# A change to a kernel

A Trainium2 kernel in Tile for eight cores. Each change is traced through the code before it is run; then its result is given, and at the end why.

## The inputs

From the reference program:

~~~python
kernel_name = 'mk_recurrent_d1_jaxref_r2_4894c2'
_drawn_inputs = setup_float32
def setup_float32(seed: int=0):
    np.random.seed(seed)
    _w = jnp.asarray
    def _L0_attn_setup():
        import jax, jax.numpy as jnp
        import numpy as np
        LN_EPS = 1e-05
        key = jax.random.key(0)
        ks = jax.random.split(key, 5)
        B, S, E, H = (4, 512, 512, 16)
        sd = E ** (-0.5)
        return {'x': jax.random.normal(ks[0], (B, S, E), jnp.float32), 'Wq': jax.random.normal(ks[1], (E, E), jnp.float32) * sd, 'Wk': jax.random.normal(ks[2], (E, E), jnp.float32) * sd, 'Wv': jax.random.normal(ks[3], (E, E), jnp.float32) * sd, 'bias_table': jax.random.normal(ks[4], (2 * S - 1, H), jnp.float32) * 0.02, 'ln_gamma': jnp.ones((E,), jnp.float32), 'ln_beta': jnp.zeros((E,), jnp.float32)}
    _L0_attn_in = _L0_attn_setup()
    def _L0_ffn_setup():
        import jax, jax.numpy as jnp
        import numpy as np
        import math
        BETA = 0.9
        THRESHOLD = 1.0
        NUM_STEPS = 5
        ALPHA = 2.0
        @jax.custom_vjp
        def spike_fn(u):
            return (u > 0).astype(u.dtype)
        def _spike_fwd(u):
            return (spike_fn(u), u)
        def _spike_bwd(u, g):
            s = jnp.pi / 2.0 * ALPHA * u
            return (g * (ALPHA / 2.0) / (1.0 + s * s),)
        spike_fn.defvjp(_spike_fwd, _spike_bwd)
        key = jax.random.key(0)
        k1, k2, k3 = jax.random.split(key, 3)
        n_embd = 512
        x = jax.random.normal(k1, (4, 1024, n_embd), dtype=jnp.float32)
        W_fc = jax.random.normal(k2, (4 * n_embd, n_embd), dtype=jnp.float32) / math.sqrt(n_embd)
        W_proj = jax.random.normal(k3, (n_embd, 4 * n_embd), dtype=jnp.float32) / math.sqrt(4 * n_embd)
        return {'x': x, 'W_fc': W_fc, 'W_proj': W_proj}
    _L0_ffn_in = _L0_ffn_setup()
    _d = {'L0_attn_x': _L0_attn_in['x'], 'L0_attn_Wq': _L0_attn_in['Wq'], 'L0_attn_Wk': _L0_attn_in['Wk'], 'L0_attn_Wv': _L0_attn_in['Wv'], 'L0_attn_bias_table': _L0_attn_in['bias_table'], 'L0_attn_ln_gamma': _L0_attn_in['ln_gamma'], 'L0_attn_ln_beta': _L0_attn_in['ln_beta'], 'L0_ffn_W_fc': _L0_ffn_in['W_fc'], 'L0_ffn_W_proj': _L0_ffn_in['W_proj']}
    _x0 = _d['L0_attn_x']
    _d['L0_attn_x'] = jax.random.normal(jax.random.fold_in(jax.random.key(0), 1), (8, 1024, 512), dtype=_x0.dtype)
    del _x0
    return _d
def setup_float32(seed=0):
    import zlib
    import numpy as np
    out = dict(_drawn_inputs(seed))
    spreads = {'L0_attn_ln_gamma': (1.0, 0.2), 'L0_attn_ln_beta': (0.0, 0.1)}
    factors = {'L0_attn_Wq': 6.036, 'L0_attn_Wk': 5.863}
    for name, (base, spread) in spreads.items():
        noise = np.random.default_rng([zlib.crc32(name.encode()), seed]).standard_normal(out[name].shape)
        drawn = base * np.exp(spread * noise) if base else spread * noise
        out[name] = jnp.asarray(drawn.astype(out[name].dtype))
    for name, factor in factors.items():
        out[name] = (out[name] * factor).astype(out[name].dtype)
    return out
def setup_inputs():
    return {k: jnp.asarray(v).astype(jnp.bfloat16) for k, v in setup_float32(0).items()}
~~~

## The kernel

This version passes the check below.

~~~python
import contextlib
import numpy as np
import concourse.bass as bass
import concourse.tile as tile
from concourse import mybir
from concourse.masks import make_identity
BF = mybir.dt.bfloat16
F32 = mybir.dt.float32
I32 = mybir.dt.int32
U16 = mybir.dt.uint16
AF = mybir.ActivationFunctionType
ALU = mybir.AluOpType
PSUM = bass.MemoryType.PSUM
DRAM = bass.MemoryType.DRAM
S, E, H, D, F = 1024, 512, 16, 32, 2048
NB, EK, FT = 8, 4, 16
SCALE = E ** -0.5
LN_EPS = 1e-5
SHIFT = 4.0
SUM_LO, SUM_HI = 1e-30, 1e30
XW = 1152
TABW = 1280
MESH = ("core_a", "core_b", "hbm")
def input_shard_spec():
    return {
        "L0_attn_x": (MESH, None, None),
        "L0_attn_Wq": (("core_a", "core_b"), "hbm"),
        "L0_attn_Wk": (("core_a", "core_b"), "hbm"),
        "L0_attn_Wv": (("core_a", "core_b"), "hbm"),
        "L0_ffn_W_fc": (MESH, None),
        "L0_ffn_W_proj": (None, MESH),
    }
def _spike_count(y):
    mem = np.float32(0.0)
    count = 0
    for _ in range(5):
        reset = np.float32(1.0) if mem - np.float32(1.0) > 0 else np.float32(0.0)
        mem = np.float32(np.float32(np.float32(0.9) * mem) + y) - reset
        count += int(mem - np.float32(1.0) > 0)
    return count
def _spike_thresholds():
    found = []
    for k in range(1, 6):
        lo, hi = np.float32(0.0), np.float32(2.0)
        while np.nextafter(lo, hi) < hi:
            mid = np.float32((lo + hi) / np.float32(2.0))
            if _spike_count(mid) >= k:
                hi = mid
            else:
                lo = mid
        found.append(float(lo))
    return found
def kernel(tc, ins, outs):
    nc = tc.nc
    out = outs[0]
    x_in = ins["L0_attn_x"]
    groups = [list(range(8))]
    thresholds = _spike_thresholds()
    levels = [(k / 5.0) / (1.0 + np.exp(-k / 5.0)) for k in range(1, 6)]
    with contextlib.ExitStack() as stack:
        pool = lambda name, bufs, **kw: stack.enter_context(tc.tile_pool(name=name, bufs=bufs, **kw))
        const = pool("const", 1)
        small = pool("small", 8)
        work = pool("work", 2)
        ppool = pool("p", 25)
        xtoep = pool("xtoep", 2)
        gat = pool("gat", 2)
        dram = pool("dram", 1, space=DRAM)
        sc_pool = pool("sc", 3, space=PSUM)
        misc_pool = pool("misc", 2, space=PSUM)
        def misc(shape, dt=F32):
            return misc_pool.tile(shape, dt, name="misc", tag="misc")
        x_sb = const.tile([128, NB, E], BF, name="x_sb")
        wsh = ppool.tile([128, 3, 256], BF, name="wsh", tag="p")
        for i, nm in enumerate("kqv"):
            nc.scalar.dma_start(out=wsh[:, i, :], in_=ins["L0_attn_W" + nm][:, :])
        for t in range(NB):
            nc.sync.dma_start(out=x_sb[:, t, :], in_=x_in[0, t * 128:(t + 1) * 128, :])
        tab = work.tile([128, 8, H], BF, name="tab", tag="tab", bufs=1)
        rows = 2 * 512 - 1
        nc.scalar.dma_start(out=tab[:, 0:7, :], in_=ins["L0_attn_bias_table"][0:896, :].rearrange("(a p) h -> p a h", p=128))
        nc.scalar.dma_start(out=tab[0:127, 7, :], in_=ins["L0_attn_bias_table"][896:rows, :])
        fsh = ppool.tile([128, 2, 512], BF, name="fsh", tag="p")
        nc.scalar.dma_start(out=fsh[:], in_=ins["L0_ffn_W_fc"][:, :].rearrange("(i p) c -> p i c", p=128))
        psh = ppool.tile([128, 4, 256], BF, name="psh", tag="p")
        nc.scalar.dma_start(out=psh[:], in_=ins["L0_ffn_W_proj"][:, :].rearrange("(a p) c -> p a c", p=128))
        gamma = const.tile([128, E], BF, name="gamma")
        beta = const.tile([128, E], BF, name="beta")
        for t, nm in ((gamma, "gamma"), (beta, "beta")):
            nc.scalar.dma_start(out=t[:], in_=ins["L0_attn_ln_" + nm][:].unsqueeze(0).broadcast_to([128, E]))
        ident = const.tile([128, 128], BF, name="ident")
        make_identity(nc, ident[:])
        flip = const.tile([128, 128], BF, name="flip")
        nc.vector.tensor_copy(flip[:], ident[:, ::-1])
        negone = const.tile([128, 128], BF, name="negone")
        nc.vector.memset(negone[:], -1.0)
        blk = const.tile([128, 128], BF, name="blk")
        nc.vector.memset(blk[:], 0.0)
        for j in range(4):
            nc.vector.memset(blk[32 * j:32 * j + 32, 32 * j:32 * j + 32], 1.0)
        nexpo = const.tile([128, 1], F32, name="nexpo")
        nc.gpsimd.memset(nexpo[:], -0.5)
        onecol = const.tile([128, 1], BF, name="onecol")
        nc.vector.memset(onecol[:], 1.0)
        def gather(dst, src):
            with tc.collective(replica_groups=groups, shared_outs=[dst[:]], sems=1) as cc:
                (recv,) = cc.sems
                inc = cc.remote_dma_broadcast_einops(dst[:], src, remote_sem=recv, repeat="R p f -> S p R f")
                cc.wait_inc(recv, inc, acquire=[dst[:]])
        wq_all = gat.tile([128, 8, 768], BF, name="wq_all", tag="big")
        wmine = ppool.tile([128, 3, 2, 128], BF, name="wmine", tag="p")
        ps = misc([128, 3, 2, 128], BF)
        for i in range(3):
            for j in range(2):
                nc.tensor.transpose(ps[:, i, j, :], wsh[:, i, j * 128:(j + 1) * 128], ident[:])
        nc.vector.tensor_copy(wmine[:], ps[:])
        gather(wq_all, wmine[:].rearrange("p i j c -> p (i j c)"))
        wview = wq_all[:].rearrange("p (a b) (i j c) -> p a b i j c", b=2, i=3, j=2)
        def wqkv(nm, g, e):
            return wview[:, g, e // 2, "kqv".index(nm), e % 2, :]
        xnT = const.tile([128, EK, S], BF, name="xnT")
        xnR = [ppool.tile([128, 2, 512], BF, name="xnR", tag="p") for _ in range(EK)]
        def norm_stats(src):
            st = small.tile([128, 6], F32, name="st", tag="st")
            nc.vector.bn_stats(st[:], src)
            mv = small.tile([128, 2], F32, name="mv", tag="mv")
            nc.vector.bn_aggr(mv[:], st[:])
            rstd = small.tile([128, 1], F32, name="rstd", tag="rstd")
            nc.gpsimd.tensor_scalar(rstd[:], mv[:, 1:2], LN_EPS, None, op0=ALU.add)
            nc.gpsimd.tensor_tensor(rstd[:], rstd[:], nexpo[:], op=ALU.pow)
            return mv, rstd
        for t in range(NB):
            mv, rstd = norm_stats(x_sb[:, t, :])
            xn = work.tile([128, E], BF, name="xn", tag="xn")
            nc.vector.tensor_scalar(xn[:], x_sb[:, t, :], mv[:, 0:1], rstd[:], op0=ALU.subtract, op1=ALU.mult)
            ps = sc_pool.tile([128, EK, 128], F32, name="xr", tag="sc")
            for e in range(EK):
                nc.tensor.matmul(ps[:, e, :], xn[:, e * 128:(e + 1) * 128], flip[:], start=e == 0, stop=e == EK - 1)
            for e in range(EK):
                nc.scalar.copy(xnR[e][:, t // 4, (t % 4) * 128:(t % 4 + 1) * 128], ps[:, e, :])
            ps = misc([128, EK, 128], BF)
            for e in range(EK):
                nc.tensor.transpose(ps[:, e, :], xn[:, e * 128:(e + 1) * 128], ident[:])
            nc.scalar.copy(xnT[:, :, t * 128:(t + 1) * 128], ps[:])
        kT = const.tile([128, 4, S], BF, name="kT")
        qT = const.tile([128, 4, S], BF, name="qT")
        kvar = const.tile([128, 4], F32, name="kvar")
        SH = {}
        def proj_k(g):
            for c in range(2):
                ps = misc([128, 512])
                for e in range(EK):
                    nc.tensor.matmul(ps[:], wqkv("k", g, e), xnR[e][:, c, :], start=e == 0, stop=e == EK - 1)
                nc.vector.tensor_copy(kT[:, g, c * 512:(c + 1) * 512], ps[:])
            junk = ppool.tile([128, S], BF, name="ksq", tag="p")
            ss = small.tile([128, 1], F32, name="ss", tag="ss")
            nc.scalar.activation(junk[:], kT[:, g, :], AF.Square, accum_out=ss[:])
            ssb = small.tile([128, 1], BF, name="ssb", tag="ssb")
            nc.vector.tensor_copy(ssb[:], ss[:])
            ps = misc([128, 1])
            nc.tensor.matmul(ps[:], blk[:], ssb[:], start=True, stop=True)
            nc.vector.tensor_scalar(kvar[:, g:g + 1], ps[:], SHIFT * SHIFT / (D * S), None, op0=ALU.mult)
        def proj_q(g, hf):
            cols = slice(hf * 512, hf * 512 + 512)
            ps = misc([128, 512])
            for e in range(EK):
                nc.tensor.matmul(ps[:], wqkv("q", g, e), xnT[:, e, cols], start=e == 0, stop=e == EK - 1)
            nc.vector.tensor_copy(qT[:, g, cols], ps[:])
            qsq = work.tile([128, 512], BF, name="qsq", tag="qsq", bufs=1)
            nc.vector.tensor_tensor(qsq[:], qT[:, g, cols], qT[:, g, cols], op=ALU.mult)
            ps2 = misc([128, 512])
            nc.tensor.matmul(ps2[:], blk[:], qsq[:], start=True, stop=True)
            sh = work.tile([128, 512], U16, name="shift", tag="shift", bufs=5)
            SH[(g, hf)] = sh[:].bitcast(BF)
            msq = work.tile([128, 512], BF, name="msq", tag="msq", bufs=1)
            nc.vector.tensor_scalar(msq[:], ps2[:], kvar[:, g:g + 1], None, op0=ALU.mult)
            half = work.tile([128, 512], U16, name="half", tag="half", bufs=1)
            nc.vector.tensor_scalar(half[:], msq[:].bitcast(U16), 1, None, op0=ALU.logical_shift_right)
            nc.vector.tensor_scalar(sh[:], half[:], float(0x1FBD), None, op0=ALU.add)
        V1 = const.tile([128, NB, H, 34], BF, name="V1")
        nc.gpsimd.memset(V1[:, :, :, 32:33], 1.0)
        def proj_v(tb):
            ps = misc([128, 512])
            for e in range(EK):
                nc.tensor.matmul(ps[:].rearrange("p (a c) -> p a c", a=4), xnR[e][:, tb // 4, (tb % 4) * 128:(tb % 4 + 1) * 128],
                                 wview[:, :, e // 2, 2, e % 2, :], start=e == 0, stop=e == EK - 1)
            nc.vector.tensor_copy(V1[:, tb, :, 0:32], ps[:].rearrange("p (h d) -> p h d", d=32))
        VP = []
        def prefix_v():
            Vp = gat.tile([128, NB - 1, E], BF, name="Vp", tag="big")
            VP.append(Vp)
            acc = ppool.tile([128, E], F32, name="vacc", tag="p")
            for i in range(7):
                v = V1[:, i, :, 0:32]
                av = acc[:].rearrange("p (h d) -> p h d", d=32)
                if i == 0:
                    nc.gpsimd.tensor_copy(av, v)
                else:
                    nc.gpsimd.tensor_tensor(av, av, v, op=ALU.add)
                nc.gpsimd.tensor_copy(Vp[:, i, :], acc[:])
        tabd = dram.tile([H, TABW], BF, name="tabd")
        def table():
            ps = misc([128, 8, 128], BF)
            for a in range(8):
                n = 128 if a < 7 else 127
                nc.tensor.transpose(ps[0:H, a, 0:n], tab[0:n, a, :], ident[0:n, 0:n])
            tabT = work.tile([H, TABW], BF, name="tabT", tag="tabT", bufs=1)
            flat = ps[0:H].rearrange("p a c -> p (a c)")
            nc.vector.tensor_copy(tabT[:, 0:rows], flat[:, 0:rows])
            nc.vector.tensor_copy(tabT[:, rows:TABW], flat[:, rows - 1:rows].broadcast_to([H, TABW - rows]))
            nc.sync.dma_start(out=tabd[:], in_=tabT[:])
        wfcT = const.tile([128, 8, EK * 256], BF, name="wfcT")
        wpT = const.tile([128, 8, 2 * E], BF, name="wpT")
        def share_fc():
            mine = ppool.tile([128, EK, 2, 128], BF, name="fmine", tag="p")
            for i in range(2):
                ps = misc([128, EK, 128], BF)
                for e in range(EK):
                    nc.tensor.transpose(ps[:, e, :], fsh[:, i, e * 128:(e + 1) * 128], ident[:])
                nc.vector.tensor_copy(mine[:, :, i, :], ps[:])
            gather(wfcT, mine[:].rearrange("p e i c -> p (e i c)"))
        def share_proj():
            mine = ppool.tile([128, 2, 4, 128], BF, name="pmine", tag="p")
            for i in range(2):
                ps = misc([128, 4, 128], BF)
                for a in range(4):
                    nc.tensor.transpose(ps[:, a, :], psh[:, a, i * 128:(i + 1) * 128], ident[:])
                nc.vector.tensor_copy(mine[:, i, :, :], ps[:])
            gather(wpT, mine[:].rearrange("p i a c -> p (i a c)"))
        o_bias = const.tile([128, NB, E], BF, name="o_bias")
        o_sb = const.tile([128, NB, E], BF, name="o_sb")
        def bias_pair(pr):
            ps = misc([128, NB, 2, 32])
            for jj in range(2):
                h = pr * 2 + jj
                xt = xtoep.tile([128, XW], BF, name="xt", tag="xt")
                src = bass.AP(tabd.tensor, tabd.offset + h * TABW, [[1, 128], [1, XW]])
                nc.sync.dma_start(out=xt[:], in_=src)
                for dd in range(0, -8, -1):
                    nb = NB + dd
                    nc.tensor.matmul(ps[:, 0:nb, jj, :], xt[:, (dd + 7) * 128:(dd + 8) * 128], V1[:, -dd:NB, h, 0:32],
                                     start=dd == 0, stop=False)
                nc.tensor.matmul(ps[:, 1:NB, jj, :], xt[:, 1024:1152], VP[0][:, :, h * 32:h * 32 + 32], start=False, stop=True)
            nc.vector.tensor_copy(o_bias[:, :, pr * 64:pr * 64 + 64], ps[:].rearrange("p s j d -> p s (j d)"))
        P = {}
        def burst(u, tb):
            hf, g = divmod(u, 4)
            pp = [ppool.tile([128, 2, 512], BF, name="p", tag="p") for _ in range(2)]
            P[(u, tb)] = pp
            sc = [sc_pool.tile([128, 2, 512], F32, name="sc", tag="sc") for _ in range(2)]
            for j in range(4):
                r = slice(32 * j, 32 * j + 32)
                nc.tensor.matmul(sc[j // 2][:, j % 2, :], kT[r, g, tb * 128:(tb + 1) * 128], qT[r, g, hf * 512:hf * 512 + 512],
                                 start=True, stop=False, tile_position=(32 * j, 0))
            for j in range(4):
                r = slice(32 * j, 32 * j + 1)
                nc.tensor.matmul(sc[j // 2][:, j % 2, :], negone[r, :], SH[(g, hf)][r, :],
                                 start=False, stop=True, tile_position=(32 * j, 0))
            for i in range(2):
                nc.scalar.activation(pp[i][:], sc[i][:], AF.Exp, scale=SCALE)
        rsum = const.tile([128, 2, H, 4], F32, name="rsum")
        def pv(u, i):
            hf, g = divmod(u, 4)
            ps = misc([128, 2, 4, 33])
            for jj in range(2):
                h = g * 4 + 2 * i + jj
                for sb in range(4):
                    for tb in range(NB):
                        nc.tensor.matmul(ps[:, jj, sb, :], P[(u, tb)][i][:, jj, sb * 128:(sb + 1) * 128], V1[:, tb, h, 0:33],
                                         start=tb == 0, stop=tb == NB - 1)
            h0 = g * 4 + 2 * i
            rs = rsum[:, hf, h0:h0 + 2, :]
            nc.vector.tensor_copy(rs, ps[:, :, :, 32])
            rcp = small.tile([128, 2, 4], F32, name="rcp", tag="rcp")
            nc.vector.reciprocal(rcp[:], rs)
            rb = rcp[:].unsqueeze(3).broadcast_to([128, 2, 4, 32])
            sl = (slice(None), slice(hf * 4, hf * 4 + 4), slice(h0 * 32, h0 * 32 + 64))
            ov = o_sb[sl].rearrange("p s (j d) -> p j s d", j=2)
            bv = o_bias[sl].rearrange("p s (j d) -> p j s d", j=2)
            tmp = work.tile([128, 2, 4, 32], F32, name="tmp", tag="tmp")
            nc.vector.tensor_tensor(tmp[:], ps[:, :, :, 0:32], rb, op=ALU.mult)
            nc.gpsimd.tensor_tensor(ov, bv, tmp[:], op=ALU.add)
        hT = {}
        def fc(hf, ft):
            if ft % 2 == 0:
                hT[(hf, ft // 2)] = ppool.tile([128, 2, 512], BF, name="hT", tag="p")
            ps = misc([128, 512])
            for e in range(EK):
                nc.tensor.matmul(ps[:], wfcT[:, ft // 2, e * 256 + (ft % 2) * 128:e * 256 + (ft % 2) * 128 + 128],
                                 xnT[:, e, hf * 512:hf * 512 + 512], start=e == 0, stop=e == EK - 1)
            u = work.tile([128, 512], BF, name="u", tag="u")
            nc.vector.tensor_scalar(u[:], ps[:], 0.0, None, op0=ALU.max)
            nc.gpsimd.tensor_tensor(hT[(hf, ft // 2)][:, ft % 2, :], u[:], u[:], op=ALU.mult)
        G = {}
        def proj(hf, tt):
            ps = misc([128, 512])
            for ft in range(FT):
                nc.tensor.matmul(ps[:], hT[(hf, ft // 2)][:, ft % 2, tt * 128:(tt + 1) * 128],
                                 wpT[:, ft // 2, (ft % 2) * E:(ft % 2 + 1) * E], start=ft == 0, stop=ft == FT - 1)
            y = ppool.tile([128, 512], F32, name="y", tag="p")
            nc.vector.tensor_copy(y[:], ps[:])
            gt = work.tile([128, E], BF, name="g", tag="g", bufs=4)
            G[hf * 4 + tt] = gt
            nc.vector.tensor_scalar(gt[:], y[:], thresholds[0], float(levels[0]), op0=ALU.is_gt, op1=ALU.mult)
            for k in range(1, 5):
                lv = work.tile([128, 512], BF, name="lv", tag="lv")
                nc.vector.tensor_scalar(lv[:], y[:], thresholds[k], float(levels[k]), op0=ALU.is_gt, op1=ALU.mult)
                nc.vector.tensor_tensor(gt[:], gt[:], lv[:], op=ALU.max)
        def normed(sb):
            mv, rstd = norm_stats(o_sb[:, sb, :])
            z = work.tile([128, E], BF, name="z", tag="z", bufs=3)
            nc.vector.tensor_scalar(z[:], o_sb[:, sb, :], mv[:, 0:1], rstd[:], op0=ALU.subtract, op1=ALU.mult)
            nc.vector.tensor_tensor(z[:], z[:], gamma[:], op=ALU.mult)
            nc.vector.tensor_tensor(z[:], z[:], beta[:], op=ALU.add)
            return z
        def finish(sb, z):
            fin = gat.tile([128, E], BF, name="fin", tag="fin")
            every = gat.tile([128, 8, E], BF, name="every", tag="big")
            nc.vector.tensor_tensor(z[:], z[:], G[sb][:], op=ALU.mult)
            nc.vector.tensor_tensor(fin[:], z[:], x_sb[:, sb, :], op=ALU.add)
            gather(every, fin[:])
            nc.sync.dma_start(out=out[:, sb * 128:(sb + 1) * 128, :].rearrange("r p e -> p r e"), in_=every[:])
        def check_sums():
            ok = work.tile([128, 128], F32, name="ok", tag="ok", bufs=1)
            rs = rsum[:].rearrange("p a h s -> p (a h s)")
            nc.vector.tensor_scalar(ok[:], rs, SUM_LO, None, op0=ALU.is_ge)
            nc.vector.scalar_tensor_tensor(ok[:], rs, SUM_HI, ok[:], op0=ALU.is_le, op1=ALU.mult)
            low = small.tile([128, 1], BF, name="low", tag="low", bufs=1)
            nc.vector.tensor_reduce(low[:], ok[:], axis=mybir.AxisListType.X, op=ALU.min)
            ps = misc([1, 1])
            nc.tensor.matmul(ps[:], low[:], onecol[:], start=True, stop=True)
            flag = small.tile([1, 1], I32, name="flag", tag="flag", bufs=1)
            nc.vector.tensor_copy(flag[:], ps[:])
            return flag
        def true_max_attention():
            with tc.For_i(0, NB, 1) as sb:
                qs = work.tile([128, 4, 128], BF, name="qs", tag="qsq", bufs=1)
                nc.vector.tensor_copy(qs[:], qT[:, :, bass.ds(sb * 128, 128)])
                slots = [ppool.tile([128, 2, 512], BF, name="slow_p", tag="p") for _ in range(4)]
                for h in range(H):
                    g, j = divmod(h, 4)
                    r = slice(32 * j, 32 * j + 32)
                    sc = sc_pool.tile([128, 2, 512], F32, name="sc", tag="sc")
                    for c in range(2):
                        nc.tensor.matmul(sc[:, c, :], qs[r, g, :], kT[r, g, c * 512:(c + 1) * 512],
                                         start=True, stop=True, tile_position=(32 * j, 0))
                    mx = small.tile([128, 1], F32, name="mx", tag="mx")
                    nc.vector.tensor_reduce(mx[:], sc[:].rearrange("p a c -> p (a c)"), axis=mybir.AxisListType.X, op=ALU.max)
                    nc.vector.tensor_scalar(mx[:], mx[:], -SCALE, None, op0=ALU.mult)
                    p, pT = slots[h % 2], slots[2 + h % 2]
                    nc.scalar.activation(p[:], sc[:], AF.Exp, scale=SCALE, bias=mx[:])
                    for c in range(2):
                        ps = misc([128, 4, 128], BF)
                        for i in range(4):
                            nc.tensor.transpose(ps[:, i, :], p[:, c, i * 128:(i + 1) * 128], ident[:])
                        nc.vector.tensor_copy(pT[:, c, :], ps[:].rearrange("p i c -> p (i c)"))
                    ps = misc([128, 33])
                    for tb in range(NB):
                        nc.tensor.matmul(ps[:], pT[:, tb // 4, (tb % 4) * 128:(tb % 4 + 1) * 128], V1[:, tb, h, 0:33],
                                         start=tb == 0, stop=tb == NB - 1)
                    rc = small.tile([128, 1], F32, name="rc", tag="rc")
                    nc.vector.reciprocal(rc[:], ps[:, 32:33])
                    sl = (slice(None), bass.ds(sb, 1), slice(h * 32, h * 32 + 32))
                    nc.vector.scalar_tensor_tensor(o_sb[sl].rearrange("p s d -> p (s d)"), ps[:, 0:32], rc[:],
                                                   o_bias[sl].rearrange("p s d -> p (s d)"), op0=ALU.mult, op1=ALU.add)
        proj_k(0)
        proj_q(0, 0)
        table()
        share_fc()
        share_proj()
        filler = []
        def add(cost, fn, *a, by=99):
            filler.append((cost, fn, a, by))
        for tb in range(NB):
            add(1.05, proj_v, tb, by=1)
        add(2.5, proj_k, 1, by=1)
        add(1.3, proj_q, 1, 0, by=1)
        add(0.0, prefix_v, by=1)
        add(1.8, bias_pair, 0, by=1)
        add(1.8, bias_pair, 1, by=1)
        for g in range(2, 4):
            add(2.5, proj_k, g, by=g)
            add(1.3, proj_q, g, 0, by=g)
            add(1.8, bias_pair, 2 * g - 2, by=g)
            add(1.8, bias_pair, 2 * g - 1, by=g)
        add(1.3, proj_q, 0, 1, by=4)
        add(1.8, bias_pair, 6, by=4)
        add(1.8, bias_pair, 7, by=4)
        for g in range(1, 4):
            add(1.3, proj_q, g, 1, by=4 + g)
            for ft in range(g * 4 - 4, g * 4):
                add(1.05, fc, 0, ft)
        for ft in range(12, 16):
            add(1.05, fc, 0, ft)
        total = sum(f[0] for f in filler)
        credit = 0.0
        def emit(i=0):
            nonlocal credit
            c, fn, a, by = filler.pop(i)
            credit -= c
            fn(*a)
        for u in range(8):
            while any(f[3] <= u for f in filler):
                emit(next(i for i, f in enumerate(filler) if f[3] <= u))
            for tb in range(NB):
                burst(u, tb)
                if u > 0 and tb in (0, 1):
                    pv(u - 1, tb)
                credit += total / 64.0
                while filler and credit >= filler[0][0]:
                    emit()
        pv(7, 0)
        pv(7, 1)
        while filler:
            emit()
        flag = check_sums()
        proj(0, 0)
        good = nc.values_load(flag[0:1, 0:1], min_val=0, max_val=128)
        with tc.If(good < 128):
            true_max_attention()
        z = normed(0)
        for sb in range(NB):
            if sb:
                z = normed(sb)
                if sb == 4:
                    for ft in range(FT):
                        fc(1, ft)
                proj(sb // 4, sb % 4)
            finish(sb, z)
~~~

## The check

Each version is built for the chip and then run in the instruction-level simulator with its race detector on. The run must end, and the outputs must be finite and agree with the reference within bounds. A version can fail by a data race, a semaphore race, a deadlock, NaN or inf, wrong values, a read of memory that it has not written, or a refusal by the build. The simulator fills memory that was never written with NaN and refuses most reads of bytes that still belong to an earlier tile. Tile gives a tile its slot at its first write; tiles of one tag take their slots in the order in which the code first writes them, while other ready work may be reordered; a deadlock over slots is found when the kernel is built. The race detector takes semaphore waits and drains, with what follows from them, as order. Queue order serves between TensorE's matmuls and transposes, except in the row-tile case below; on another engine it does not order a compute instruction's write after an earlier compute instruction's read, whatever the distance. It also counts as data races, when nothing orders them, two engines on one PSUM bank and 32-partition quadrant, reads included; two matmuls from different row tiles of one tiling mode into one bank and quadrant; and two Pool instructions in which different Q7 cores both read or both write the same 16 partitions, the cores being counted from each operand's start partition. A wait on an engine's compute instruction covers its earlier compute instructions. Most reads of SBUF or PSUM bytes last written under another tensor's name are refused, padding included.

## Change 1, to the kernel above

~~~diff
--- before.py
+++ after.py
@@ -62,7 +62,7 @@
         const = pool("const", 1)
         small = pool("small", 8)
         work = pool("work", 2)
-        ppool = pool("p", 25)
+        ppool = pool("p", 26)
         xtoep = pool("xtoep", 2)
         gat = pool("gat", 2)
         dram = pool("dram", 1, space=DRAM)
@@ -93,7 +93,7 @@
         flip = const.tile([128, 128], BF, name="flip")
         nc.vector.tensor_copy(flip[:], ident[:, ::-1])
         negone = const.tile([128, 128], BF, name="negone")
-        nc.vector.memset(negone[:], -1.0)
+        nc.vector.memset(negone[:], -1.0 / D)
         blk = const.tile([128, 128], BF, name="blk")
         nc.vector.memset(blk[:], 0.0)
         for j in range(4):
@@ -147,6 +147,7 @@
         kvar = const.tile([128, 4], F32, name="kvar")
         SH = {}
         def proj_k(g):
+            yield 2.1
             for c in range(2):
                 ps = misc([128, 512])
                 for e in range(EK):
@@ -154,20 +155,23 @@
                 nc.vector.tensor_copy(kT[:, g, c * 512:(c + 1) * 512], ps[:])
             junk = ppool.tile([128, S], BF, name="ksq", tag="p")
             ss = small.tile([128, 1], F32, name="ss", tag="ss")
-            nc.scalar.activation(junk[:], kT[:, g, :], AF.Square, accum_out=ss[:])
+            nc.vector.scalar_tensor_tensor(junk[:], kT[:, g, :], 1.0, kT[:, g, :], op0=ALU.mult, op1=ALU.mult, accum_out=ss[:])
             ssb = small.tile([128, 1], BF, name="ssb", tag="ssb")
             nc.vector.tensor_copy(ssb[:], ss[:])
+            yield 0.1
             ps = misc([128, 1])
             nc.tensor.matmul(ps[:], blk[:], ssb[:], start=True, stop=True)
             nc.vector.tensor_scalar(kvar[:, g:g + 1], ps[:], SHIFT * SHIFT / (D * S), None, op0=ALU.mult)
         def proj_q(g, hf):
+            yield 1.05
             cols = slice(hf * 512, hf * 512 + 512)
             ps = misc([128, 512])
             for e in range(EK):
                 nc.tensor.matmul(ps[:], wqkv("q", g, e), xnT[:, e, cols], start=e == 0, stop=e == EK - 1)
             nc.vector.tensor_copy(qT[:, g, cols], ps[:])
-            qsq = work.tile([128, 512], BF, name="qsq", tag="qsq", bufs=1)
+            qsq = work.tile([128, 512], BF, name="qsq", tag="qsq")
             nc.vector.tensor_tensor(qsq[:], qT[:, g, cols], qT[:, g, cols], op=ALU.mult)
+            yield 0.27
             ps2 = misc([128, 512])
             nc.tensor.matmul(ps2[:], blk[:], qsq[:], start=True, stop=True)
             sh = work.tile([128, 512], U16, name="shift", tag="shift", bufs=5)
@@ -180,6 +184,7 @@
         V1 = const.tile([128, NB, H, 34], BF, name="V1")
         nc.gpsimd.memset(V1[:, :, :, 32:33], 1.0)
         def proj_v(tb):
+            yield 1.05
             ps = misc([128, 512])
             for e in range(EK):
                 nc.tensor.matmul(ps[:].rearrange("p (a c) -> p a c", a=4), xnR[e][:, tb // 4, (tb % 4) * 128:(tb % 4 + 1) * 128],
@@ -187,6 +192,7 @@
             nc.vector.tensor_copy(V1[:, tb, :, 0:32], ps[:].rearrange("p (h d) -> p h d", d=32))
         VP = []
         def prefix_v():
+            yield 0.0
             Vp = gat.tile([128, NB - 1, E], BF, name="Vp", tag="big")
             VP.append(Vp)
             acc = ppool.tile([128, E], F32, name="vacc", tag="p")
@@ -229,19 +235,30 @@
             gather(wpT, mine[:].rearrange("p i a c -> p (i a c)"))
         o_bias = const.tile([128, NB, E], BF, name="o_bias")
         o_sb = const.tile([128, NB, E], BF, name="o_sb")
+        started = set()
+        def half_heads(t, pr, hf):
+            return t[:, hf * 4:hf * 4 + 4, pr * 64:pr * 64 + 64]
         def bias_pair(pr):
-            ps = misc([128, NB, 2, 32])
+            ps = None
             for jj in range(2):
                 h = pr * 2 + jj
                 xt = xtoep.tile([128, XW], BF, name="xt", tag="xt")
                 src = bass.AP(tabd.tensor, tabd.offset + h * TABW, [[1, 128], [1, XW]])
                 nc.sync.dma_start(out=xt[:], in_=src)
+                yield 0.9
+                if jj == 0:
+                    ps = misc([128, NB, 2, 32])
                 for dd in range(0, -8, -1):
                     nb = NB + dd
                     nc.tensor.matmul(ps[:, 0:nb, jj, :], xt[:, (dd + 7) * 128:(dd + 8) * 128], V1[:, -dd:NB, h, 0:32],
                                      start=dd == 0, stop=False)
                 nc.tensor.matmul(ps[:, 1:NB, jj, :], xt[:, 1024:1152], VP[0][:, :, h * 32:h * 32 + 32], start=False, stop=True)
             nc.vector.tensor_copy(o_bias[:, :, pr * 64:pr * 64 + 64], ps[:].rearrange("p s j d -> p s (j d)"))
+            started.add(pr)
+            for hf in range(2):
+                if (pr, hf) in started:
+                    ov = half_heads(o_sb, pr, hf)
+                    nc.gpsimd.tensor_tensor(ov, ov, half_heads(o_bias, pr, hf), op=ALU.add)
         P = {}
         def burst(u, tb):
             hf, g = divmod(u, 4)
@@ -253,7 +270,7 @@
                 nc.tensor.matmul(sc[j // 2][:, j % 2, :], kT[r, g, tb * 128:(tb + 1) * 128], qT[r, g, hf * 512:hf * 512 + 512],
                                  start=True, stop=False, tile_position=(32 * j, 0))
             for j in range(4):
-                r = slice(32 * j, 32 * j + 1)
+                r = slice(32 * j, 32 * j + 32)
                 nc.tensor.matmul(sc[j // 2][:, j % 2, :], negone[r, :], SH[(g, hf)][r, :],
                                  start=False, stop=True, tile_position=(32 * j, 0))
             for i in range(2):
@@ -261,27 +278,33 @@
         rsum = const.tile([128, 2, H, 4], F32, name="rsum")
         def pv(u, i):
             hf, g = divmod(u, 4)
-            ps = misc([128, 2, 4, 33])
+            pr = g * 2 + i
+            ps = None
             for jj in range(2):
-                h = g * 4 + 2 * i + jj
+                yield 0.85
+                if jj == 0:
+                    ps = misc([128, 2, 4, 33])
                 for sb in range(4):
                     for tb in range(NB):
-                        nc.tensor.matmul(ps[:, jj, sb, :], P[(u, tb)][i][:, jj, sb * 128:(sb + 1) * 128], V1[:, tb, h, 0:33],
+                        nc.tensor.matmul(ps[:, jj, sb, :], P[(u, tb)][i][:, jj, sb * 128:(sb + 1) * 128], V1[:, tb, 2 * pr + jj, 0:33],
                                          start=tb == 0, stop=tb == NB - 1)
-            h0 = g * 4 + 2 * i
-            rs = rsum[:, hf, h0:h0 + 2, :]
+            rs = rsum[:, hf, 2 * pr:2 * pr + 2, :]
             nc.vector.tensor_copy(rs, ps[:, :, :, 32])
             rcp = small.tile([128, 2, 4], F32, name="rcp", tag="rcp")
             nc.vector.reciprocal(rcp[:], rs)
             rb = rcp[:].unsqueeze(3).broadcast_to([128, 2, 4, 32])
-            sl = (slice(None), slice(hf * 4, hf * 4 + 4), slice(h0 * 32, h0 * 32 + 64))
-            ov = o_sb[sl].rearrange("p s (j d) -> p j s d", j=2)
-            bv = o_bias[sl].rearrange("p s (j d) -> p j s d", j=2)
-            tmp = work.tile([128, 2, 4, 32], F32, name="tmp", tag="tmp")
-            nc.vector.tensor_tensor(tmp[:], ps[:, :, :, 0:32], rb, op=ALU.mult)
-            nc.gpsimd.tensor_tensor(ov, bv, tmp[:], op=ALU.add)
+            ov = half_heads(o_sb, pr, hf).rearrange("p s (j d) -> p j s d", j=2)
+            if pr in started:
+                bv = half_heads(o_bias, pr, hf).rearrange("p s (j d) -> p j s d", j=2)
+                tmp = work.tile([128, 2, 4, 32], F32, name="tmp", tag="tmp")
+                nc.vector.tensor_tensor(tmp[:], ps[:, :, :, 0:32], rb, op=ALU.mult)
+                nc.gpsimd.tensor_tensor(ov, bv, tmp[:], op=ALU.add)
+            else:
+                nc.vector.tensor_tensor(ov, ps[:, :, :, 0:32], rb, op=ALU.mult)
+            started.add((pr, hf))
         hT = {}
-        def fc(hf, ft):
+        def fc(hf, ft, late=False):
+            yield 1.05
             if ft % 2 == 0:
                 hT[(hf, ft // 2)] = ppool.tile([128, 2, 512], BF, name="hT", tag="p")
             ps = misc([128, 512])
@@ -289,8 +312,14 @@
                 nc.tensor.matmul(ps[:], wfcT[:, ft // 2, e * 256 + (ft % 2) * 128:e * 256 + (ft % 2) * 128 + 128],
                                  xnT[:, e, hf * 512:hf * 512 + 512], start=e == 0, stop=e == EK - 1)
             u = work.tile([128, 512], BF, name="u", tag="u")
-            nc.vector.tensor_scalar(u[:], ps[:], 0.0, None, op0=ALU.max)
-            nc.gpsimd.tensor_tensor(hT[(hf, ft // 2)][:, ft % 2, :], u[:], u[:], op=ALU.mult)
+            dst = hT[(hf, ft // 2)][:, ft % 2, :]
+            if late:
+                nc.scalar.activation(u[:], ps[:], AF.Relu)
+                eng = nc.vector if ft % 2 else nc.gpsimd
+                eng.tensor_tensor(dst, u[:], u[:], op=ALU.mult)
+            else:
+                nc.vector.tensor_scalar(u[:], ps[:], 0.0, None, op0=ALU.max)
+                nc.gpsimd.tensor_tensor(dst, u[:], u[:], op=ALU.mult)
         G = {}
         def proj(hf, tt):
             ps = misc([128, 512])
@@ -298,7 +327,7 @@
                 nc.tensor.matmul(ps[:], hT[(hf, ft // 2)][:, ft % 2, tt * 128:(tt + 1) * 128],
                                  wpT[:, ft // 2, (ft % 2) * E:(ft % 2 + 1) * E], start=ft == 0, stop=ft == FT - 1)
             y = ppool.tile([128, 512], F32, name="y", tag="p")
-            nc.vector.tensor_copy(y[:], ps[:])
+            nc.scalar.copy(y[:], ps[:])
             gt = work.tile([128, E], BF, name="g", tag="g", bufs=4)
             G[hf * 4 + tt] = gt
             nc.vector.tensor_scalar(gt[:], y[:], thresholds[0], float(levels[0]), op0=ALU.is_gt, op1=ALU.mult)
@@ -334,7 +363,7 @@
             return flag
         def true_max_attention():
             with tc.For_i(0, NB, 1) as sb:
-                qs = work.tile([128, 4, 128], BF, name="qs", tag="qsq", bufs=1)
+                qs = work.tile([128, 4, 128], BF, name="qs", tag="qsq")
                 nc.vector.tensor_copy(qs[:], qT[:, :, bass.ds(sb * 128, 128)])
                 slots = [ppool.tile([128, 2, 512], BF, name="slow_p", tag="p") for _ in range(4)]
                 for h in range(H):
@@ -363,58 +392,83 @@
                     sl = (slice(None), bass.ds(sb, 1), slice(h * 32, h * 32 + 32))
                     nc.vector.scalar_tensor_tensor(o_sb[sl].rearrange("p s d -> p (s d)"), ps[:, 0:32], rc[:],
                                                    o_bias[sl].rearrange("p s d -> p (s d)"), op0=ALU.mult, op1=ALU.add)
-        proj_k(0)
-        proj_q(0, 0)
+        from collections import deque
+        def run(gen):
+            for _ in gen:
+                pass
+        class Filler:
+            def __init__(self):
+                self.items = deque()
+                self.cost = None
+                self.gen = None
+            def add(self, gen, front=False):
+                (self.items.appendleft if front else self.items.append)(gen)
+            def spend(self, credit):
+                while True:
+                    if self.gen is None:
+                        if not self.items:
+                            return 0.0
+                        self.gen = self.items.popleft()
+                        self.cost = next(self.gen, None)
+                    if self.cost is not None and credit < self.cost * 0.6:
+                        return credit
+                    if self.cost is not None:
+                        credit -= self.cost
+                        self.cost = next(self.gen, None)
+                    if self.cost is None:
+                        self.gen = None
+        def weave(*gens):
+            live = list(gens)
+            pending = [next(g, None) for g in live]
+            while any(p is not None for p in pending):
+                for i, g in enumerate(live):
+                    if pending[i] is not None:
+                        yield pending[i]
+                        pending[i] = next(g, None)
         table()
         share_fc()
         share_proj()
-        filler = []
-        def add(cost, fn, *a, by=99):
-            filler.append((cost, fn, a, by))
-        for tb in range(NB):
-            add(1.05, proj_v, tb, by=1)
-        add(2.5, proj_k, 1, by=1)
-        add(1.3, proj_q, 1, 0, by=1)
-        add(0.0, prefix_v, by=1)
-        add(1.8, bias_pair, 0, by=1)
-        add(1.8, bias_pair, 1, by=1)
-        for g in range(2, 4):
-            add(2.5, proj_k, g, by=g)
-            add(1.3, proj_q, g, 0, by=g)
-            add(1.8, bias_pair, 2 * g - 2, by=g)
-            add(1.8, bias_pair, 2 * g - 1, by=g)
-        add(1.3, proj_q, 0, 1, by=4)
-        add(1.8, bias_pair, 6, by=4)
-        add(1.8, bias_pair, 7, by=4)
-        for g in range(1, 4):
-            add(1.3, proj_q, g, 1, by=4 + g)
-            for ft in range(g * 4 - 4, g * 4):
-                add(1.05, fc, 0, ft)
-        for ft in range(12, 16):
-            add(1.05, fc, 0, ft)
-        total = sum(f[0] for f in filler)
+        order = tc.manual_schedule(engines={mybir.EngineType.PE})
+        order.__enter__()
+        run(weave(proj_k(0), proj_q(0, 0), proj_v(0), proj_v(1), proj_v(2)))
+        fill = Filler()
+        for tb in range(3, NB):
+            fill.add(proj_v(tb))
+        fill.add(weave(proj_k(1), proj_q(1, 0)))
+        fill.add(prefix_v())
+        fill.add(weave(proj_k(2), proj_q(2, 0)))
+        fill.add(weave(proj_k(3), proj_q(3, 0), fc(0, 0), fc(0, 1)))
+        def seq(*gens):
+            for g in gens:
+                yield from g
+        for pr in range(8):
+            fill.add(bias_pair(pr))
+            if pr % 2 == 0:
+                fill.add(weave(proj_q(pr // 2, 1), seq(fc(0, 2 + pr), fc(0, 3 + pr))))
+        for ft in range(10, FT):
+            fill.add(fc(0, ft))
         credit = 0.0
-        def emit(i=0):
-            nonlocal credit
-            c, fn, a, by = filler.pop(i)
-            credit -= c
-            fn(*a)
         for u in range(8):
-            while any(f[3] <= u for f in filler):
-                emit(next(i for i, f in enumerate(filler) if f[3] <= u))
             for tb in range(NB):
                 burst(u, tb)
-                if u > 0 and tb in (0, 1):
-                    pv(u - 1, tb)
-                credit += total / 64.0
-                while filler and credit >= filler[0][0]:
-                    emit()
-        pv(7, 0)
-        pv(7, 1)
-        while filler:
-            emit()
+                if tb == 0:
+                    attn = seq(pv(u - 1, 0), pv(u - 1, 1)) if u else iter(())
+                    left = next(attn, None)
+                    steps = 2
+                else:
+                    steps = 1
+                credit += 1.3
+                while left is not None and steps:
+                    credit -= left
+                    left = next(attn, None)
+                    steps -= 1
+                credit = fill.spend(credit)
+        fill.spend(1e9)
+        run(pv(7, 0))
+        run(pv(7, 1))
         flag = check_sums()
         proj(0, 0)
+        order.__exit__(None, None, None)
         good = nc.values_load(flag[0:1, 0:1], min_val=0, max_val=128)
         with tc.If(good < 128):
             true_max_attention()
@@ -424,6 +478,6 @@
                 z = normed(sb)
                 if sb == 4:
                     for ft in range(FT):
-                        fc(1, ft)
+                        run(fc(1, ft, late=True))
                 proj(sb // 4, sb % 4)
             finish(sb, z)
~~~

### Trace

**Step 1. Hunks in order.**
- `ppool` 25 to 26 slots of 2 KiB; `negone` becomes -1/32.
- `proj_k`, `proj_q`, `proj_v`, `prefix_v`, `bias_pair`, `pv` and `fc` become generators that yield a cost before each part.
- The k square sum moves from ACT to DVE `scalar_tensor_tensor` with `accum_out`; `qsq` goes to 2 slots.
- `bias_pair` and `pv` take their misc tile after a yield and may finish in either order, settled by `started`.
- The shift matmul contracts 32 rows instead of 1.
- `fc(late=True)` uses ACT Relu and alternates DVE and Pool; `y` is copied by ACT.
- A credit `Filler` and `weave` replace the forced `by=` deadlines; PE is put under `tc.manual_schedule`.

**Step 2. Shift value.** Are all 32 rows of `SH[(g, hf)][r, :]` written and equal? `ps2` is `blk` times `qsq`, and `blk` has a 32×32 block of ones per head, so every row of a block holds that head's sum. `kvar` comes from the same `blk` and is equal per block too. `sh[:]` is written whole. The sum is 32 · (-1/32) · sh = -sh, and -1/32 is exact in bf16. QK and shift matmuls of head j use the same `tile_position=(32 * j, 0)`, and each j has its own bank (`[128, 2, 512]` fp32 is two banks). No second row tile meets an open bank, and reuse of `sc` follows the Exp that read it.

**Step 3. Square sum.** `in0` and `in1` are the same `kT[:, g, :]`, so both SBUF inputs start in one quadrant. `ss` is fp32 and `junk` is whole. Does `accum_out` add? The Trainium skill describes an accumulator output for such ops but not its reduction for this one; the intended sum is the ordinary reading. A residual doubt remains here.

**Step 4. Generator protocol.** `spend` fetches the upcoming cost, subtracts it, and calls `next`, which runs that part. `weave` primes every generator; `proj_k`, `proj_q` and `fc` do nothing before their first yield. A last part runs in the `next` that returns None. Nothing is skipped.

**Step 5. Does every burst find its `SH` key?** Without `by=`, a late `proj_q` would raise KeyError. With B the cumulative credit, an item runs if B minus spent is at least 0.6 of its cost.
- u=0 gains 8 · 1.3 = 10.4. `proj_v` 3..7 spend 5.25. `proj_k(1)` part 1 needs 6.51, so runs at tb=5 (7.8), spent 7.35. At tb=6 (9.1) the rest follows, to 8.77, with `prefix_v`. SH(1,0) exists before u=1. At tb=7 `proj_k(2)` part 1 runs, spent 10.87.
- u=1 loses 4 · 0.85, net 7.0. At tb=3, B=12.2: `proj_q(2,0)` ends at spent 12.29. At tb=5 `proj_k(3)` part 1, at tb=6 `proj_q(3,0)` part 1 and `fc(0,0)`, at tb=7 `fc(0,1)`, spent 17.54.
- u=2, tb=2, B=17.9: the pending 0.1 and 0.27 finish SH(3,0), spent 17.91, before u=3.
- The later weaves end at spent 23.13, 30.15, 37.17 and 44.19, against B of 31.4, 38.4, 45.4 and 52.4 at the ends of u=3, 4, 5 and 6. All hf=1 keys are ready in time.

The margins are whole trips except small ones that have later trips to spare.

**Step 6. V1 and VP.** `proj_v` 0..2 run before the loop and 3..7 in u=0, so `pv(0, 0)` at u=1 reads written values. `VP` is filled in u=0 and the first `bias_pair` starts in u=2.

**Step 7. Misc slots, two.** Can three be held under fixed PE order? `pv(u-1,0)` does both its parts at tb=0 with no filler between. `pv(u-1,1)` holds a bank from tb=1 to tb=2. A `bias_pair` may hold the other across its second yield, but it is not woven: the filler runs nothing else until it ends. Its last matmul needs only xt, V1 and VP, so its bank frees before a following filler asks. The woven parts hold no misc tile across a yield. At most two are held; no cycle.

**Step 8. Accumulation bits.** In `pv` each `(jj, sb)` group closes before the next `start=True`; work interleaved at the yield goes to other banks. In `bias_pair`, jj=0 is complete when jj=1 clears the bank's bits. Data is kept by that clear, as the Trainium skill's PSUM page states.

**Step 9. p slots.** Burst u adds 16. At `burst(u,0)` there are 16+2 live, then `pv(u-1,0)` frees 8; tb=1 and tb=2 bring 14, and `pv(u-1,1)` frees 8 more. `xnR` (4) is last read in `proj_k(3)` part 1, which precedes `fc(0,0)`'s first `hT` in the weave. Before it: 18+4, plus `ksq` and `vacc`, is 24. After it: 18+8 `hT` = 26, reached at u=7, since `fc(0,15)` runs by u=6 tb=7. This equals the pool. Early `fmine` and `pmine` leave with their gathers, which wait on no P tile. Even a shortage at `burst(u,0)` would not stop PE from reaching `pv(u-1,0)`. Later 8 `hT` + 8 `hT` + `y` fit.

**Step 10. Other tags.** `shift` has 5 slots: SH(1,1), the sixth, is written in u=3 and needs SH(0,0), last read in u=0. SH(2,1) and SH(3,1) likewise follow finished bursts. `xt` has two slots, each released by its head's matmuls.

**Step 11. Space in bytes.** const 94304 (six of 8192, V1 8704, two weights of 16384, the rest 3680); small 2112; work 27904; p 53248; xtoep 4608; gat 24576+2048. Total 208800 against about 208 KiB. It fits by about 4,000.

**Step 12. `o_sb` halves.** If `pr in started`, `pv` adds the bias; otherwise it writes the product, adds `(pr, hf)`, and `bias_pair` later adds `o_bias` for each started hf. Each tail runs unsplit, so the bias enters exactly once. The pair at hf=1 always comes after its bias or is caught likewise: bias 7 ends at spent 45.99, before `pv(7, 1)`. Tile orders the Pool read after the DVE write. The new DVE output has three free dims (j, s, d); the old Pool `tensor_tensor` had that shape, and DVE may write SBUF from one PSUM input. An extra bf16 rounding is small.

**Step 13. Late `fc` and `y`.** ACT reads PSUM; the squares are SBUF to SBUF on DVE or Pool into separate halves. The fp32 copy keeps `y` for the thresholds. `qs` shares tag `qsq` at the same count and is fully written.

**Step 14. PE order.** `tc.manual_schedule` is not printed; read as program order, steps 7 and 9 find no cycle. `proj(0, 0)` lies inside, the If outside.

**Step 15. Weighing.** No fault was found. The riskiest new access is `SH[(g, hf)][r, :]` over 32 rows with no deadline; the whole write of `sh[:]` and the credit count of step 5 close it. Residual doubts are `accum_out` and the unprinted scheduler call. The forecast is a pass.

Verdict before the run: it passes the check (chance of passing: 80 in 100).

### Result

The version passed the check.

## Why change 1 passed

A near version deadlocked:

~~~text
concourse.bass_interp.DeadlockException: Deadlock detected!
Tile p_2403 (needed by I-2415, InstActivation from kernel.py::277) is waiting for a slot of tag 'p' (without tag= or offset=, a tile's tag is its name) of pool 'p' (bufs=26); all of that tag's slots are held by hT_1277, hT_1610, hT_1943, hT_2280, hT_2372, hT_980, p_2010, p_2011, p_2049, p_2050, p_2074, p_2075, p_2159, p_2160, p_2206, p_2207, p_2266, p_2267, p_2289, p_2290, p_2321, p_2322, p_2347, p_2348, p_2381, p_2382.
[cut]
~~~

From that version to this one:

~~~diff
--- before.py
+++ after.py
@@ -452,8 +452,16 @@
             for tb in range(NB):
                 burst(u, tb)
-                if u > 0 and tb == 1:
-                    fill.add(pv(u - 1, 1), front=True)
-                    fill.add(pv(u - 1, 0), front=True)
-                credit = fill.spend(credit + 1.3)
+                if tb == 0:
+                    attn = seq(pv(u - 1, 0), pv(u - 1, 1)) if u else iter(())
+                    left = next(attn, None)
+                    steps = 2
+                else:
+                    steps = 1
+                credit += 1.3
+                while left is not None and steps:
+                    credit -= left
+                    left = next(attn, None)
+                    steps -= 1
+                credit = fill.spend(credit)
         fill.spend(1e9)
         run(pv(7, 0))
~~~

The tightest place is the 26 slots of tag 'p'. From u = 1 on, 16 + 2 'p' tiles are alive after `burst(u, 0)`, so old tiles must be freed before the next bursts. At `tb == 0`, `steps = 2` runs both parts of `pv(u - 1, 0)`, outside `fill.spend` and before `burst(u, 1)` in PE order, which frees 8. One step each at tb 1 and 2 finishes `pv(u - 1, 1)` and frees 8 more. The peak is 18 + 8 `hT` = 26, which just fits.

The near version queued `pv` with `front=True` only after `burst(u, 1)`. A generator already in `self.gen` still went first, and each part waited as long as `credit < self.cost * 0.6` held. Its message lists 6 `hT` and 20 'p': ten bursts of two tiles, eight of the old u and two of the new, with `p_2403` waiting for a third.

Likely, as the rest is cut: `burst(u, 2)`'s Exp lacks a slot, its two tiles hold `sc`, `burst(u, 3)` cannot get a second of the 3 `sc` slots, and PE, in fixed order, never reaches the `pv` part that frees 'p'. The rule, that a tile waits for a slot of its tag, is in the message.

On a chip. No chip run of this version is shown, and a pass in the simulator leaves that open.

The trace in hindsight. The forecast was right, and step 9 decided it: the slots count, 14 at tb=2 and 26 at the peak, agrees with the code. The recount also confirms step 5 (`B=12.2` against a need of 12.18 for the last part of `proj_q(2, 0)`; `fc(0,15)` at u=6 tb=7, B 52.4 against 51.87) and step 11 (208800 bytes). Step 15 ranked the `SH` read as riskiest, while the near version shows that the tighter place was step 9. Step 3 rested on an assumed sum for `accum_out` and step 14 on the unprinted `tc.manual_schedule`; the pass shows only that neither failed this check.

To carry over. When work that frees pool slots is moved into a cost-driven queue while one engine's order is fixed, count the tag's live tiles at each trip, and check that the freeing matmuls stand in that order before the first instruction that cannot proceed without their slots.
